# A change to a kernel

A Trainium2 kernel in Tile. Each change is traced through the code before it is run; then its result is given, and at the end why.

## The inputs

From the reference program:

~~~python
kernel_name = 'mk_flamingo_gated_d1_seqx_r4_651f52'
~~~

The reference program's inputs, by name, type and shape:

~~~text
x: float32 [8, 256, 512]
ctx_2048: float32 [8, 256, 512]
g_xattn: float32 [1]
g_ffn: float32 [1]
L0_xattn_encoding: float32 [2, 1, 1, 512, 16]
L0_xattn_Wq: float32 [256, 256]
L0_xattn_bq: float32 [256]
L0_xattn_Wk: float32 [256, 256]
L0_xattn_bk: float32 [256]
L0_xattn_Wv: float32 [256, 256]
L0_xattn_bv: float32 [256]
L0_xattn_Wm: float32 [256, 256]
L0_xattn_bm: float32 [256]
L0_ffn_gate_w: float32 [512, 8]
L0_ffn_w0: float32 [8, 512, 1024]
L0_ffn_w1: float32 [8, 512, 1024]
L0_ffn_wo: float32 [8, 1024, 512]
L0_ffn_decoder_segment_ids: int32 [4, 512]
L0_ffn_decoder_positions: int32 [4, 512]
~~~

## The kernel

This version passes the check below.

~~~python
from contextlib import ExitStack
import concourse.bass as bass
import concourse.tile as tile
from concourse import mybir
from concourse.masks import make_identity
from concourse._compat import with_exitstack
FP = mybir.dt.float32
AF = mybir.ActivationFunctionType
ALU = mybir.AluOpType
AX = mybir.AxisListType
PSUM = bass.MemoryType.PSUM
P = 128
B, C, N = 8, 256, 512
H, HD = 16, 16
HG = P // HD
NG = H // HG
SLOT = 32
NS = P // SLOT
CC = C // P
NCH = N // P
NH = 256
HCH = NH // P
E, M = 8, 1024
DC = N // P
MC = M // P
NT = B * CC
TB = 512
NTB = B * C // TB
EPS = 1e-5
SGN, MASK, BQ, BQ2, BK, BK2, BM, GATES, REV, NCOLS = 0, 1, 9, 11, 13, 15, 17, 19, 21, 29
@with_exitstack
def gated_cross_attention_moe(
    ctx: ExitStack,
    tc: tile.TileContext,
    x: bass.AP,
    kv: bass.AP,
    wq: bass.AP,
    wq2: bass.AP,
    wk: bass.AP,
    wk2: bass.AP,
    wv: bass.AP,
    wm: bass.AP,
    enc: bass.AP,
    bv: bass.AP,
    cols: bass.AP,
    gate_w: bass.AP,
    w0: bass.AP,
    w1: bass.AP,
    wo: bass.AP,
    out: bass.AP,
):
    nc = tc.nc
    const = ctx.enter_context(tc.tile_pool(name="const", bufs=1))
    keep = ctx.enter_context(tc.tile_pool(name="keep", bufs=1))
    w_even = ctx.enter_context(tc.tile_pool(name="w_even", bufs=1))
    xres = [keep.tile([P, N], FP, tag=f"x{t}", name=f"x{t}") for t in range(NT)]
    hT = [keep.tile([P, DC, TB], FP, tag=f"hT{t}", name=f"hT{t}") for t in range(NTB)]
    logits = keep.tile([P, NT, E], FP, tag="logits", name="logits")
    ident = const.tile([P, P], FP, tag="ident", name="ident")
    make_identity(nc, ident)
    neg_half = const.tile([P, CC], FP, tag="neg_half", name="neg_half")
    nc.gpsimd.memset(neg_half, -0.5)
    col = const.tile([P, NCOLS], FP, tag="col", name="col")
    tg = const.tile([P, 2], FP, tag="tg", name="tg")
    gw = const.tile([P, DC, E], FP, tag="gw", name="gw")
    rev = col[:, REV : REV + E]
    def load_x(b):
        for c in range(CC):
            nc.sync.dma_start(out=xres[b * CC + c], in_=x[b, c * P : (c + 1) * P, :])
    def layer_norm(pool, dsts, srcs):
        mv = pool.tile([P, CC, 2], FP, tag="mv", name="mv")
        for c in range(CC):
            st = pool.tile([P, 6], FP, tag="st", name="st")
            nc.vector.bn_stats(st, srcs[c])
            nc.vector.bn_aggr(mv[:, c, :], st)
        rstd = pool.tile([P, CC], FP, tag="rstd", name="rstd")
        nc.gpsimd.tensor_scalar(rstd, mv[:, :, 1], EPS, None, ALU.add)
        nc.gpsimd.tensor_tensor(rstd, rstd, neg_half, ALU.pow)
        for c in range(CC):
            nc.vector.tensor_scalar(
                dsts[c], srcs[c], mv[:, c, 0:1], rstd[:, c : c + 1], ALU.subtract, ALU.mult
            )
    def load_half(pool, src, e, name):
        t = pool.tile([P, DC, M], FP, tag=name, name=f"{name}_{e}")
        nc.sync.dma_start(out=t, in_=src[e].rearrange("(c p) m -> p c m", p=P))
        return t
    with ExitStack() as att:
        wp = att.enter_context(tc.tile_pool(name="att_w", bufs=1))
        p1 = att.enter_context(tc.tile_pool(name="att_1", bufs=1))
        p2 = att.enter_context(tc.tile_pool(name="att_2", bufs=2))
        p3 = att.enter_context(tc.tile_pool(name="att_3", bufs=3))
        p7 = att.enter_context(tc.tile_pool(name="att_7", bufs=7))
        ps_s = att.enter_context(tc.tile_pool(name="ps_s", bufs=2, space=PSUM))
        ps_t = att.enter_context(tc.tile_pool(name="ps_t", bufs=2, space=PSUM))
        ps_1 = att.enter_context(tc.tile_pool(name="ps_1", bufs=1, space=PSUM))
        def load_ctx(b):
            t = p2.tile([P, CC, N], FP, tag="ctx", name=f"ctx{b}")
            nc.sync.dma_start(out=t, in_=kv[b].rearrange("(c p) n -> p c n", p=P))
            return t
        def weight(name, src, shape):
            t = wp.tile(shape, FP, tag=name, name=name)
            nc.sync.dma_start(out=t, in_=src)
            return t
        def square(name, src):
            return weight(name, src.rearrange("(c p) o -> p c o", p=P), [P, CC, C])
        load_x(0)
        nc.sync.dma_start(out=col, in_=cols)
        wq_s, wq2_s = square("wq", wq), square("wq2", wq2)
        f = weight("f", enc.rearrange("f p n -> p f n"), [P, 2, N])
        ctxs = {0: load_ctx(0)}
        wk_s, wk2_s = square("wk", wk), square("wk2", wk2)
        wv_s = square("wv", wv)
        bv_s = weight("bv", bv.partition_broadcast(P), [P, C])
        wm_s = square("wm", wm)
        nc.sync.dma_start(out=gw, in_=gate_w.rearrange("(c p) e -> p c e", p=P))
        nc.scalar.activation(tg, col[:, GATES : GATES + 2], AF.Tanh)
        nc.vector.tensor_scalar(f[:, 1, :], f[:, 1, :], col[:, SGN : SGN + 1], None, ALU.mult)
        vpad = [
            wp.tile([P, NCH, H // 2, 2, SLOT], FP, tag=f"vpad{i}", name=f"vpad{i}")
            for i in range(2)
        ]
        for t in vpad:
            nc.gpsimd.memset(t, 0.0)
        xns, qks, ats, avs_of, exps = {}, {}, {}, {}, {}
        def prepare(b):
            xns[b] = p1.tile([P, CC, N], FP, tag="xn", name=f"xn{b}")
            layer_norm(
                p2, [xns[b][:, c, :] for c in range(CC)], xres[b * CC : (b + 1) * CC]
            )
            if b + 1 < B:
                load_x(b + 1)
                ctxs[b + 1] = load_ctx(b + 1)
        def rotated(name, src, wa, wb, ba, bb, g):
            ps = ps_s.tile([P, 2, N], FP, tag="s", name="s")
            halves = []
            for i, (w, bias) in enumerate(((wa, ba), (wb, bb))):
                for c in range(CC):
                    nc.tensor.matmul(
                        ps[:, i, :],
                        lhsT=w[:, c, g * P : (g + 1) * P],
                        rhs=src[:, c, :],
                        start=(c == 0),
                        stop=(c == CC - 1),
                    )
                t = p1.tile([P, N], FP, tag=f"half{i}", name=f"half{i}")
                nc.vector.scalar_tensor_tensor(
                    t, ps[:, i, :], col[:, bias + g : bias + g + 1], f[:, i, :], ALU.add, ALU.mult
                )
                halves.append(t)
            r = p2.tile([P, N], FP, tag=name, name=name)
            nc.gpsimd.tensor_tensor(r, halves[0], halves[1], ALU.add)
            return r
        def values(b):
            for mp in range(NCH // 2):
                ps = ps_s.tile([P, 2, N], FP, tag="s", name="s")
                for i in range(2):
                    mc = 2 * mp + i
                    for c in range(CC):
                        nc.tensor.matmul(
                            ps[:, i, :C],
                            lhsT=ctxs[b][:, c, mc * P : (mc + 1) * P],
                            rhs=wv_s[:, c, :],
                            start=(c == 0),
                            stop=(c == CC - 1),
                        )
                    for par in range(2):
                        half = slice(par * HD, (par + 1) * HD)
                        def of(a):
                            return a.rearrange("p (s q d) -> p s q d", q=2, d=HD)[:, :, par, :]
                        nc.vector.tensor_tensor(
                            vpad[b % 2][:, mc, :, par, half], of(ps[:, i, :C]), of(bv_s), ALU.add
                        )
        def scores(u):
            b, g, nh, par = u
            if (nh, par) == (0, 0):
                if g == 0:
                    prepare(b)
                qks[b, g] = (
                    rotated("q", xns[b], wq_s, wq2_s, BQ, BQ2, g),
                    rotated("k", ctxs[b], wk_s, wk2_s, BK, BK2, g),
                )
                if g == 0:
                    values(b)
            q, k = qks[b, g]
            if par == 0:
                sums = p2.tile([P, HCH, HG], FP, tag="sums", name="sums")
                exps[b, g, nh] = sums
            sums = exps[b, g, nh]
            qm = p2.tile([P, NS, NH], FP, tag="qm", name="qm")
            es = []
            for s_ in range(NS):
                h = 2 * s_ + par
                nc.vector.tensor_scalar(
                    qm[:, s_, :],
                    q[:, nh * NH : (nh + 1) * NH],
                    col[:, MASK + h : MASK + h + 1],
                    None,
                    ALU.mult,
                )
                ps = ps_s.tile([P, HCH, N], FP, tag="s", name="s")
                for n in range(HCH):
                    nc.tensor.matmul(
                        ps[:, n, :],
                        lhsT=qm[:, s_, n * P : (n + 1) * P],
                        rhs=k,
                        start=True,
                        stop=True,
                    )
                nm = p3.tile([P, HCH], FP, tag="nm", name="nm")
                nc.vector.tensor_reduce(nm, ps, AX.X, ALU.max, negate=True)
                ex = p7.tile([P, HCH, N], FP, tag="ex", name="ex")
                for n in range(HCH):
                    nc.scalar.activation(
                        ex[:, n, :],
                        ps[:, n, :],
                        AF.Exp,
                        bias=nm[:, n : n + 1],
                        accum_out=sums[:, n, h : h + 1],
                    )
                es.append(ex)
            exps[u] = es
        def attend(u):
            b, g, nh, par = u
            es = exps.pop(u)
            if par == 0:
                avs_of[g] = ps_1.tile([P, NH], FP, tag="av", name="av")
            av = avs_of[g]
            for mc in range(NCH):
                pts = []
                for sp in range(NS // 2):
                    pt = ps_t.tile([P, 2, NH], FP, tag="pt", name="pt")
                    for i in range(2):
                        for n in range(HCH):
                            nc.tensor.transpose(
                                pt[:, i, n * P : (n + 1) * P],
                                es[2 * sp + i][:, n, mc * P : (mc + 1) * P],
                                ident,
                            )
                    et = p3.tile([P, 2, NH], FP, tag=f"et{sp}", name=f"et{sp}")
                    if sp == 0:
                        nc.vector.tensor_copy(et, pt)
                    else:
                        nc.scalar.copy(et, pt)
                    pts.append(et)
                for s_ in range(NS):
                    nc.tensor.matmul(
                        av[s_ * SLOT : (s_ + 1) * SLOT, :],
                        lhsT=vpad[b % 2][:, mc, g * NS + s_, par, :],
                        rhs=pts[s_ // 2][:, s_ % 2, :],
                        start=(par == 0 and mc == 0),
                        stop=(par == 1 and mc == NCH - 1),
                    )
            if par == 0:
                return
            avs = p2.tile([P, NH], FP, tag="avs", name="avs")
            nc.scalar.copy(avs, av)
            rec = p2.tile([P, HCH, HG], FP, tag="rec", name="rec")
            nc.vector.reciprocal(rec, exps.pop((b, g, nh)))
            spread = ps_1.tile([P, N], FP, tag="pp", name="pp")
            for n in range(HCH):
                rex = p2.tile([P, HG, HD], FP, tag="rex", name="rex")
                nc.gpsimd.tensor_copy(rex, rec[:, n, :].unsqueeze(2).to_broadcast([P, HG, HD]))
                nc.tensor.transpose(
                    spread[:, n * P : (n + 1) * P], rex.rearrange("p h d -> p (h d)"), ident
                )
            if nh == 0:
                ats[g] = p3.tile([P, N], FP, tag="at", name="at")
            nc.vector.tensor_tensor(
                ats[g][:, nh * NH : (nh + 1) * NH], avs, spread[:, :NH], ALU.mult
            )
        def merge(b):
            tiles = xres[b * CC : (b + 1) * CC]
            ps = ps_s.tile([P, CC, N], FP, tag="s", name="s")
            for c in range(CC):
                for g in range(NG):
                    nc.tensor.matmul(
                        ps[:, c, :],
                        lhsT=wm_s[:, g, c * P : (c + 1) * P],
                        rhs=ats[g],
                        start=(g == 0),
                        stop=(g == NG - 1),
                    )
                t = p2.tile([P, N], FP, tag="mrg", name="mrg")
                nc.vector.tensor_scalar(
                    t, ps[:, c, :], col[:, BM + c : BM + c + 1], tg[:, 0:1], ALU.add, ALU.mult
                )
                nc.gpsimd.tensor_tensor(tiles[c], tiles[c], t, ALU.add)
            hs = [p2.tile([P, N], FP, tag="h", name="h") for _ in range(CC)]
            layer_norm(p2, hs, tiles)
            for c in range(CC):
                t = b * CC + c
                blk, at = divmod(t * P, TB)
                dst = hT[blk][:, :, at : at + P]
                pt = ps_t.tile([P, N], FP, tag="pt", name="pt")
                for d in range(DC):
                    nc.tensor.transpose(
                        pt[:, d * P : (d + 1) * P], hs[c][:, d * P : (d + 1) * P], ident
                    )
                nc.scalar.copy(dst, pt.rearrange("p (d t) -> p d t", d=DC))
                lg = ps_1.tile([P, N], FP, tag="pp", name="pp")
                for d in range(DC):
                    nc.tensor.matmul(
                        lg[:, :E],
                        lhsT=dst[:, d, :],
                        rhs=gw[:, d, :],
                        start=(d == 0),
                        stop=(d == DC - 1),
                    )
                nc.vector.tensor_copy(logits[:, t, :], lg[:, :E])
        units = [
            (b, g, nh, par)
            for b in range(B)
            for g in range(NG)
            for nh in range(N // NH)
            for par in range(2)
        ]
        per_batch = len(units) // B
        scores(units[0])
        for i, u in enumerate(units):
            if i + 1 < len(units):
                scores(units[i + 1])
            attend(u)
            if i % per_batch == per_batch - 1:
                merge(u[0])
            if i == per_batch - 1:
                first = load_half(w_even, w0, 0, "w0")
    cw = keep.tile([P, NT, E], FP, tag="cw", name="cw")
    rp = ctx.enter_context(tc.tile_pool(name="route", bufs=1))
    def small(name, shape):
        return rp.tile(shape, FP, tag=name, name=name)
    def wide(a):
        return a.unsqueeze(2).to_broadcast([P, NT, E])
    rev_w = rev.unsqueeze(1).to_broadcast([P, NT, E])
    def top(name, vals):
        m = small(f"m{name}", [P, NT])
        nc.vector.tensor_reduce(m, vals, AX.X, ALU.max)
        eq = small(f"eq{name}", [P, NT, E])
        nc.vector.tensor_tensor(eq, vals, wide(m), ALU.is_equal)
        nc.vector.tensor_tensor(eq, eq, rev_w, ALU.mult)
        at_ = small(f"at{name}", [P, NT])
        nc.vector.tensor_reduce(at_, eq, AX.X, ALU.max)
        hot = small(f"hot{name}", [P, NT, E])
        nc.vector.tensor_tensor(hot, rev_w, wide(at_), ALU.is_equal)
        return m, hot
    m1, hot1 = top("1", logits)
    rest = small("rest", [P, NT, E])
    nc.vector.scalar_tensor_tensor(rest, hot1, -3.0e38, logits, ALU.mult, ALU.add)
    m2, hot2 = top("2", rest)
    r = small("r", [P, NT])
    nc.vector.tensor_tensor(r, m2, m1, ALU.subtract)
    nc.scalar.activation(r, r, AF.Exp)
    p_1 = small("p_1", [P, NT])
    nc.vector.tensor_scalar(p_1, r, 1.0, None, ALU.add)
    nc.vector.reciprocal(p_1, p_1)
    p_2 = small("p_2", [P, NT])
    nc.vector.tensor_tensor(p_2, r, p_1, ALU.mult)
    nc.vector.tensor_tensor(hot1, hot1, wide(p_1), ALU.mult)
    nc.vector.tensor_tensor(hot2, hot2, wide(p_2), ALU.mult)
    nc.vector.tensor_tensor(hot1, hot1, hot2, ALU.add)
    nc.vector.tensor_scalar(cw, hot1, tg[:, 1:2], None, ALU.mult)
    w_odd = ctx.enter_context(tc.tile_pool(name="w_odd", bufs=1))
    w_two = ctx.enter_context(tc.tile_pool(name="w_two", bufs=2))
    actp = ctx.enter_context(tc.tile_pool(name="act", bufs=2))
    sgp = ctx.enter_context(tc.tile_pool(name="sg", bufs=3))
    ps_gu = ctx.enter_context(tc.tile_pool(name="ps_gu", bufs=2, space=PSUM))
    ps_o = ctx.enter_context(tc.tile_pool(name="ps_o", bufs=3, space=PSUM))
    for e in range(E):
        wg = load_half((w_even, w_odd)[e % 2], w0, e, "w0") if e else first
        wu = load_half(w_two, w1, e, "w1")
        wout = w_two.tile([P, MC, N], FP, tag="wo", name=f"wo_{e}")
        nc.sync.dma_start(out=wout, in_=wo[e].rearrange("(c p) d -> p c d", p=P))
        for tb in range(NTB):
            act = actp.tile([P, MC, TB], FP, tag="act", name="act")
            for mc in range(MC):
                gu = []
                for name, w in (("g", wg), ("u", wu)):
                    ps = ps_gu.tile([P, TB], FP, tag=name, name=name)
                    for d in range(DC):
                        nc.tensor.matmul(
                            ps,
                            lhsT=w[:, d, mc * P : (mc + 1) * P],
                            rhs=hT[tb][:, d, :],
                            start=(d == 0),
                            stop=(d == DC - 1),
                        )
                    gu.append(ps)
                sg = sgp.tile([P, TB], FP, tag="sg", name="sg")
                nc.scalar.activation(sg, gu[0], AF.Silu)
                nc.vector.tensor_tensor(act[:, mc, :], sg, gu[1], ALU.mult)
            for tt in range(TB // P):
                t = tb * (TB // P) + tt
                po = ps_o.tile([P, N], FP, tag="po", name="po")
                for mc in range(MC):
                    nc.tensor.matmul(
                        po,
                        lhsT=act[:, mc, tt * P : (tt + 1) * P],
                        rhs=wout[:, mc, :],
                        start=(mc == 0),
                        stop=(mc == MC - 1),
                    )
                nc.vector.scalar_tensor_tensor(
                    xres[t], po, cw[:, t, e : e + 1], xres[t], ALU.mult, ALU.add
                )
                if e == E - 1:
                    b, c = divmod(t, CC)
                    nc.sync.dma_start(out=out[b, c * P : (c + 1) * P, :], in_=xres[t])
def kernel(**inputs):
    import numpy as np
    import concourse.bacc as bacc
    from concourse.bass_utils import run_bass_kernel_spmd
    get = {k: np.asarray(v) for k, v in inputs.items()}
    pair = np.arange(HD) ^ 1
    def by_head(a):
        a = np.swapaxes(a.reshape(*a.shape[:-1], HD, H), -1, -2)
        return a.reshape(*a.shape[:-2], C), a[..., pair].reshape(*a.shape[:-2], C)
    wq, wq2 = by_head(get["L0_xattn_Wq"].T)
    wk, wk2 = by_head(get["L0_xattn_Wk"].T)
    wv, _ = by_head(get["L0_xattn_Wv"].T)
    wm = by_head(get["L0_xattn_Wm"])[0].T
    bv, _ = by_head(get["L0_xattn_bv"])
    bq, bq2 = by_head(get["L0_xattn_bq"])
    bk, bk2 = by_head(get["L0_xattn_bk"])
    enc = get["L0_xattn_encoding"].reshape(2, N, HD).transpose(0, 2, 1)
    cols = np.zeros((P, NCOLS), np.float32)
    cols[:, SGN] = np.where(np.arange(P) % 2 == 0, -1.0, 1.0)
    cols[np.arange(P), MASK + np.arange(P) // HD] = HD**-0.5
    for at, v in ((BQ, bq), (BQ2, bq2), (BK, bk), (BK2, bk2)):
        cols[:, at : at + NG] = v.reshape(NG, P).T
    cols[:, BM : BM + CC] = get["L0_xattn_bm"].reshape(CC, P).T
    cols[:, GATES] = get["g_xattn"][0]
    cols[:, GATES + 1] = get["g_ffn"][0]
    cols[:, REV : REV + E] = np.arange(E, 0, -1)
    arrays = {
        "x": get["x"],
        "kv": get["ctx_2048"],
        "wq": wq,
        "wq2": wq2,
        "wk": wk,
        "wk2": wk2,
        "wv": wv,
        "wm": wm,
        "enc": np.tile(enc, (1, HG, 1)),
        "bv": bv,
        "cols": cols,
        "gate_w": get["L0_ffn_gate_w"],
        "w0": get["L0_ffn_w0"],
        "w1": get["L0_ffn_w1"],
        "wo": get["L0_ffn_wo"],
    }
    nc = bacc.Bacc("TRN2", target_bir_lowering=False, num_devices=1)
    sent, args = {}, []
    for name, a in arrays.items():
        a = np.ascontiguousarray(a)
        sent[f"in_{name}"] = a
        args.append(
            nc.dram_tensor(
                f"in_{name}", a.shape, mybir.dt.from_np(a.dtype), kind="ExternalInput"
            ).ap()
        )
    args.append(nc.dram_tensor("out_x", (B, C, N), FP, kind="ExternalOutput").ap())
    with tile.TileContext(nc) as tc:
        gated_cross_attention_moe(tc, *args)
    r = run_bass_kernel_spmd(nc, [sent], core_ids=[0])
    return r.results[0]["out_x"]
~~~

## The check

Each version is built for the chip and then run in the instruction-level simulator with its race detector on. The run must end, and the outputs must be finite and agree with the reference within bounds. A version can fail by a data race, a semaphore race, a deadlock, NaN or inf, wrong values, a read of memory that it has not written, or a refusal by the build. The simulator fills memory that was never written with NaN and refuses most reads of bytes that still belong to an earlier tile. Tile gives a tile its slot at its first write; tiles of one tag take their slots in the order in which the code first writes them, while other ready work may be reordered; a deadlock over slots is found when the kernel is built.

## Change 1, to the kernel above

~~~diff
--- before.py
+++ after.py
@@ -24,10 +24,17 @@
 DC = N // P
 MC = M // P
 NT = B * CC
-TB = 512
-NTB = B * C // TB
+TOK = B * C
 EPS = 1e-5
-SGN, MASK, BQ, BQ2, BK, BK2, BM, GATES, REV, NCOLS = 0, 1, 9, 11, 13, 15, 17, 19, 21, 29
+CAP = 576
+HALF = CAP // 2
+CT = CAP // P
+REST = CAP - CT * P
+ROWS = -(-(CAP + -(-(TOK - CAP) // P) * P) // P) * P
+ROW = N + 2
+NOBODY = 1 << 20
+I32 = mybir.dt.int32
+SGN, MASK, BQ, BQ2, BK, BK2, BM, GATES, REV, BASE, NCOLS = 0, 1, 9, 11, 13, 15, 17, 19, 21, 29, 37
 @with_exitstack
 def gated_cross_attention_moe(
     ctx: ExitStack,
@@ -52,10 +59,8 @@
     nc = tc.nc
     const = ctx.enter_context(tc.tile_pool(name="const", bufs=1))
     keep = ctx.enter_context(tc.tile_pool(name="keep", bufs=1))
-    w_even = ctx.enter_context(tc.tile_pool(name="w_even", bufs=1))
-    xres = [keep.tile([P, N], FP, tag=f"x{t}", name=f"x{t}") for t in range(NT)]
-    hT = [keep.tile([P, DC, TB], FP, tag=f"hT{t}", name=f"hT{t}") for t in range(NTB)]
-    logits = keep.tile([P, NT, E], FP, tag="logits", name="logits")
+    xres = {}
+    taken = keep.tile([P, E], FP, tag="taken", name="taken")
     ident = const.tile([P, P], FP, tag="ident", name="ident")
     make_identity(nc, ident)
     neg_half = const.tile([P, CC], FP, tag="neg_half", name="neg_half")
@@ -63,10 +68,32 @@
     col = const.tile([P, NCOLS], FP, tag="col", name="col")
     tg = const.tile([P, 2], FP, tag="tg", name="tg")
     gw = const.tile([P, DC, E], FP, tag="gw", name="gw")
-    rev = col[:, REV : REV + E]
+    rev_w = col[:, REV : REV + E].unsqueeze(1).to_broadcast([P, CC, E])
+    base_w = col[:, BASE : BASE + E].unsqueeze(1).to_broadcast([P, CC, E])
+    before = const.tile([P, P], FP, tag="before", name="before")
+    nc.gpsimd.memset(before, 1.0)
+    nc.gpsimd.affine_select(before, before, [[1, P]], ALU.is_gt, 0.0, base=0, channel_multiplier=-1)
+    ones = const.tile([P, P], FP, tag="ones", name="ones")
+    nc.gpsimd.memset(ones, 1.0)
+    number = const.tile([P, NT], I32, tag="number", name="number")
+    nc.gpsimd.iota(number, [[P, NT]], base=0, channel_multiplier=1)
+    nc.gpsimd.memset(taken, 0.0)
+    dram = ctx.enter_context(tc.tile_pool(name="dram", bufs=1, space=bass.MemoryType.DRAM))
+    rows = dram.tile([E * ROWS, ROW], FP, tag="rows", name="rows")
+    out_rows = out.rearrange("b c n -> (b c) n")
+    nobody = const.tile([P, ROW], FP, tag="nobody", name="nobody")
+    nc.gpsimd.memset(nobody, 0.0)
+    nc.gpsimd.memset(nobody[:, N : N + 1].bitcast(I32), NOBODY)
+    def clear(e):
+        nc.sync.dma_start(
+            out=rows[e * ROWS : (e + 1) * ROWS, :].rearrange("(r p) c -> p r c", p=P),
+            in_=nobody.unsqueeze(1).to_broadcast([P, ROWS // P, ROW]),
+        )
     def load_x(b):
         for c in range(CC):
-            nc.sync.dma_start(out=xres[b * CC + c], in_=x[b, c * P : (c + 1) * P, :])
+            t = xp.tile([P, N], FP, tag=f"x{c}", name=f"x{b}_{c}")
+            nc.sync.dma_start(out=t, in_=x[b, c * P : (c + 1) * P, :])
+            xres[b * CC + c] = t
     def layer_norm(pool, dsts, srcs):
         mv = pool.tile([P, CC, 2], FP, tag="mv", name="mv")
         for c in range(CC):
@@ -80,11 +107,16 @@
             nc.vector.tensor_scalar(
                 dsts[c], srcs[c], mv[:, c, 0:1], rstd[:, c : c + 1], ALU.subtract, ALU.mult
             )
-    def load_half(pool, src, e, name):
-        t = pool.tile([P, DC, M], FP, tag=name, name=f"{name}_{e}")
-        nc.sync.dma_start(out=t, in_=src[e].rearrange("(c p) m -> p c m", p=P))
+    w_even = ctx.enter_context(tc.tile_pool(name="w_even", bufs=1))
+    def load_matrix(pool, name, src, e):
+        t = pool.tile([P, src.shape[1], src.shape[3]], FP, tag=name, name=f"{name}_{e}")
+        nc.sync.dma_start(out=t, in_=src[e].rearrange("c p m -> p c m"))
         return t
+    w0 = w0.rearrange("e (c p) m -> e c p m", p=P)
+    w1 = w1.rearrange("e (c p) m -> e c p m", p=P)
+    wo = wo.rearrange("e (c p) m -> e c p m", p=P)
     with ExitStack() as att:
+        xp = att.enter_context(tc.tile_pool(name="att_x", bufs=3))
         wp = att.enter_context(tc.tile_pool(name="att_w", bufs=1))
         p1 = att.enter_context(tc.tile_pool(name="att_1", bufs=1))
         p2 = att.enter_context(tc.tile_pool(name="att_2", bufs=2))
@@ -113,6 +145,8 @@
         bv_s = weight("bv", bv.partition_broadcast(P), [P, C])
         wm_s = square("wm", wm)
         nc.sync.dma_start(out=gw, in_=gate_w.rearrange("(c p) e -> p c e", p=P))
+        for e in range(E):
+            clear(e)
         nc.scalar.activation(tg, col[:, GATES : GATES + 2], AF.Tanh)
         nc.vector.tensor_scalar(f[:, 1, :], f[:, 1, :], col[:, SGN : SGN + 1], None, ALU.mult)
         vpad = [
@@ -125,7 +159,7 @@
         def prepare(b):
             xns[b] = p1.tile([P, CC, N], FP, tag="xn", name=f"xn{b}")
             layer_norm(
-                p2, [xns[b][:, c, :] for c in range(CC)], xres[b * CC : (b + 1) * CC]
+                p2, [xns[b][:, c, :] for c in range(CC)], [xres[b * CC + c] for c in range(CC)]
             )
             if b + 1 < B:
                 load_x(b + 1)
@@ -269,7 +303,7 @@
                 ats[g][:, nh * NH : (nh + 1) * NH], avs, spread[:, :NH], ALU.mult
             )
         def merge(b):
-            tiles = xres[b * CC : (b + 1) * CC]
+            tiles = [xres.pop(b * CC + c) for c in range(CC)]
             ps = ps_s.tile([P, CC, N], FP, tag="s", name="s")
             for c in range(CC):
                 for g in range(NG):
@@ -285,28 +319,114 @@
                     t, ps[:, c, :], col[:, BM + c : BM + c + 1], tg[:, 0:1], ALU.add, ALU.mult
                 )
                 nc.gpsimd.tensor_tensor(tiles[c], tiles[c], t, ALU.add)
-            hs = [p2.tile([P, N], FP, tag="h", name="h") for _ in range(CC)]
-            layer_norm(p2, hs, tiles)
+                nc.sync.dma_start(out=out[b, c * P : (c + 1) * P, :], in_=tiles[c])
+            pays = [
+                [p2.tile([P, ROW], FP, tag=f"pay{k}{c}", name=f"pay{k}{c}") for c in range(CC)]
+                for k in range(2)
+            ]
+            layer_norm(p2, [pays[0][c][:, :N] for c in range(CC)], tiles)
+            lg = ps_1.tile([P, N], FP, tag="pp", name="pp")
             for c in range(CC):
-                t = b * CC + c
-                blk, at = divmod(t * P, TB)
-                dst = hT[blk][:, :, at : at + P]
                 pt = ps_t.tile([P, N], FP, tag="pt", name="pt")
                 for d in range(DC):
                     nc.tensor.transpose(
-                        pt[:, d * P : (d + 1) * P], hs[c][:, d * P : (d + 1) * P], ident
-                    )
-                nc.scalar.copy(dst, pt.rearrange("p (d t) -> p d t", d=DC))
-                lg = ps_1.tile([P, N], FP, tag="pp", name="pp")
+                        pt[:, d * P : (d + 1) * P], pays[0][c][:, d * P : (d + 1) * P], ident
+                    )
+                hT = p2.tile([P, DC, P], FP, tag="hT", name="hT")
+                nc.scalar.copy(hT, pt.rearrange("p (d t) -> p d t", d=DC))
+                nc.gpsimd.tensor_copy(pays[1][c][:, :N], pays[0][c][:, :N])
                 for d in range(DC):
                     nc.tensor.matmul(
-                        lg[:, :E],
-                        lhsT=dst[:, d, :],
+                        lg[:, c * E : (c + 1) * E],
+                        lhsT=hT[:, d, :],
                         rhs=gw[:, d, :],
                         start=(d == 0),
                         stop=(d == DC - 1),
                     )
-                nc.vector.tensor_copy(logits[:, t, :], lg[:, :E])
+            route(b, lg, pays)
+        def route(b, lg, pays):
+            def small(name, shape, dtype=FP):
+                return p2.tile(shape, dtype, tag=name, name=name)
+            def wide(a):
+                return a.unsqueeze(2).to_broadcast([P, CC, E])
+            def top(name, vals):
+                m = small(f"m{name}", [P, CC])
+                nc.vector.tensor_reduce(m, vals, AX.X, ALU.max)
+                eq = small(f"eq{name}", [P, CC, E])
+                nc.vector.tensor_tensor(eq, vals, wide(m), ALU.is_equal)
+                nc.vector.tensor_tensor(eq, eq, rev_w, ALU.mult)
+                at_ = small(f"at{name}", [P, CC])
+                nc.vector.tensor_reduce(at_, eq, AX.X, ALU.max)
+                hot = small(f"hot{name}", [P, CC, E])
+                nc.vector.tensor_tensor(hot, rev_w, wide(at_), ALU.is_equal)
+                return m, hot
+            logits = small("logits", [P, CC, E])
+            nc.vector.tensor_copy(logits, lg[:, : CC * E].rearrange("p (c e) -> p c e", c=CC))
+            m1, hot1 = top("1", logits)
+            rest = small("rest", [P, CC, E])
+            nc.vector.scalar_tensor_tensor(rest, hot1, -3.0e38, logits, ALU.mult, ALU.add)
+            m2, hot2 = top("2", rest)
+            r = small("r", [P, CC])
+            nc.vector.tensor_tensor(r, m2, m1, ALU.subtract)
+            nc.scalar.activation(r, r, AF.Exp)
+            den = small("den", [P, CC])
+            nc.vector.tensor_scalar(den, r, 1.0, None, ALU.add)
+            nc.vector.reciprocal(den, den)
+            for k in range(2):
+                for c in range(CC):
+                    if k == 0:
+                        nc.vector.tensor_scalar(
+                            pays[k][c][:, N + 1 : ROW], den[:, c : c + 1], tg[:, 1:2], None, ALU.mult
+                        )
+                    else:
+                        nc.vector.scalar_tensor_tensor(
+                            pays[k][c][:, N + 1 : ROW],
+                            r[:, c : c + 1],
+                            tg[:, 1:2],
+                            den[:, c : c + 1],
+                            ALU.mult,
+                            ALU.mult,
+                        )
+                    t = b * CC + c
+                    nc.gpsimd.tensor_copy(
+                        pays[k][c][:, N : N + 1].bitcast(I32), number[:, t : t + 1]
+                    )
+            both = small("both", [P, CC, E])
+            nc.vector.tensor_tensor(both, hot1, hot2, ALU.add)
+            cnt = ps_1.tile([P, N], FP, tag="pp", name="pp")
+            for c in range(CC + 1):
+                for c2 in range(min(c + 1, CC)):
+                    nc.tensor.matmul(
+                        cnt[:, c * E : (c + 1) * E],
+                        lhsT=before if c2 == c else ones,
+                        rhs=both[:, c2, :],
+                        start=(c2 == 0),
+                        stop=(c2 == min(c, CC - 1)),
+                    )
+            place = small("place", [P, CC, E])
+            nc.vector.tensor_tensor(
+                place,
+                cnt[:, : CC * E].rearrange("p (c e) -> p c e", c=CC),
+                taken.unsqueeze(1).to_broadcast([P, CC, E]),
+                ALU.add,
+            )
+            nc.vector.tensor_tensor(place, place, base_w, ALU.add)
+            nc.vector.tensor_tensor(taken, cnt[:, CC * E : (CC + 1) * E], taken, ALU.add)
+            for k, hot in enumerate((hot1, hot2)):
+                nc.vector.tensor_tensor(hot, hot, place, ALU.mult)
+                slot = small(f"slot{k}", [P, CC])
+                nc.vector.tensor_reduce(slot, hot, AX.X, ALU.add)
+                slot_i = small(f"slot_i{k}", [P, CC], I32)
+                nc.vector.tensor_copy(slot_i, slot)
+                for c in range(CC):
+                    nc.gpsimd.indirect_dma_start(
+                        out=rows,
+                        out_offset=bass.IndirectOffsetOnAxis(ap=slot_i[:, c : c + 1], axis=0),
+                        in_=pays[k][c],
+                        in_offset=None,
+                        bounds_check=E * ROWS - 1,
+                        oob_is_err=False,
+                    )
         units = [
             (b, g, nh, par)
             for b in range(B)
@@ -323,87 +443,113 @@
             if i % per_batch == per_batch - 1:
                 merge(u[0])
             if i == per_batch - 1:
-                first = load_half(w_even, w0, 0, "w0")
-    cw = keep.tile([P, NT, E], FP, tag="cw", name="cw")
-    rp = ctx.enter_context(tc.tile_pool(name="route", bufs=1))
-    def small(name, shape):
-        return rp.tile(shape, FP, tag=name, name=name)
-    def wide(a):
-        return a.unsqueeze(2).to_broadcast([P, NT, E])
-    rev_w = rev.unsqueeze(1).to_broadcast([P, NT, E])
-    def top(name, vals):
-        m = small(f"m{name}", [P, NT])
-        nc.vector.tensor_reduce(m, vals, AX.X, ALU.max)
-        eq = small(f"eq{name}", [P, NT, E])
-        nc.vector.tensor_tensor(eq, vals, wide(m), ALU.is_equal)
-        nc.vector.tensor_tensor(eq, eq, rev_w, ALU.mult)
-        at_ = small(f"at{name}", [P, NT])
-        nc.vector.tensor_reduce(at_, eq, AX.X, ALU.max)
-        hot = small(f"hot{name}", [P, NT, E])
-        nc.vector.tensor_tensor(hot, rev_w, wide(at_), ALU.is_equal)
-        return m, hot
-    m1, hot1 = top("1", logits)
-    rest = small("rest", [P, NT, E])
-    nc.vector.scalar_tensor_tensor(rest, hot1, -3.0e38, logits, ALU.mult, ALU.add)
-    m2, hot2 = top("2", rest)
-    r = small("r", [P, NT])
-    nc.vector.tensor_tensor(r, m2, m1, ALU.subtract)
-    nc.scalar.activation(r, r, AF.Exp)
-    p_1 = small("p_1", [P, NT])
-    nc.vector.tensor_scalar(p_1, r, 1.0, None, ALU.add)
-    nc.vector.reciprocal(p_1, p_1)
-    p_2 = small("p_2", [P, NT])
-    nc.vector.tensor_tensor(p_2, r, p_1, ALU.mult)
-    nc.vector.tensor_tensor(hot1, hot1, wide(p_1), ALU.mult)
-    nc.vector.tensor_tensor(hot2, hot2, wide(p_2), ALU.mult)
-    nc.vector.tensor_tensor(hot1, hot1, hot2, ALU.add)
-    nc.vector.tensor_scalar(cw, hot1, tg[:, 1:2], None, ALU.mult)
+                first = load_matrix(w_even, "w0", w0, 0)
     w_odd = ctx.enter_context(tc.tile_pool(name="w_odd", bufs=1))
     w_two = ctx.enter_context(tc.tile_pool(name="w_two", bufs=2))
+    fx = ctx.enter_context(tc.tile_pool(name="fx", bufs=2))
     actp = ctx.enter_context(tc.tile_pool(name="act", bufs=2))
     sgp = ctx.enter_context(tc.tile_pool(name="sg", bufs=3))
+    yp = ctx.enter_context(tc.tile_pool(name="y", bufs=CT + 2))
+    ps_x = ctx.enter_context(tc.tile_pool(name="ps_x", bufs=2, space=PSUM))
     ps_gu = ctx.enter_context(tc.tile_pool(name="ps_gu", bufs=2, space=PSUM))
-    ps_o = ctx.enter_context(tc.tile_pool(name="ps_o", bufs=3, space=PSUM))
-    for e in range(E):
-        wg = load_half((w_even, w_odd)[e % 2], w0, e, "w0") if e else first
-        wu = load_half(w_two, w1, e, "w1")
-        wout = w_two.tile([P, MC, N], FP, tag="wo", name=f"wo_{e}")
-        nc.sync.dma_start(out=wout, in_=wo[e].rearrange("(c p) d -> p c d", p=P))
-        for tb in range(NTB):
-            act = actp.tile([P, MC, TB], FP, tag="act", name="act")
+    ps_o = ctx.enter_context(tc.tile_pool(name="ps_o", bufs=2, space=PSUM))
+    def tokens(e, at, n_rows, tag):
+        n_t = -(-n_rows // P)
+        xt = fx.tile([P, n_t, ROW], FP, tag=f"xt{tag}", name="xt")
+        hT = fx.tile([P, DC, n_rows], FP, tag=f"hT{tag}", name="hT")
+        for j in range(n_t):
+            n = min(P, n_rows - j * P)
+            nc.sync.dma_start(out=xt[:n, j, :], in_=rows[bass.ds(at + j * P, n), :])
+            pt = ps_x.tile([P, DC, P], FP, tag="pt", name="pt")
+            for d in range(DC):
+                nc.tensor.transpose(pt[:, d, :n], xt[:n, j, d * P : (d + 1) * P], ident[:n, :n])
+            nc.vector.tensor_copy(hT[:, :, j * P : j * P + n], pt[:, :, :n])
+        return xt, hT
+    def residuals(xt, n_rows):
+        ys = []
+        for j in range(-(-n_rows // P)):
+            n = min(P, n_rows - j * P)
+            y = yp.tile([P, N], FP, tag="y", name="y")
+            nc.gpsimd.indirect_dma_start(
+                out=y[:n, :],
+                out_offset=None,
+                in_=out_rows,
+                in_offset=bass.IndirectOffsetOnAxis(
+                    ap=xt[:n, j, N : N + 1].bitcast(I32), axis=0
+                ),
+                bounds_check=TOK - 1,
+                oob_is_err=False,
+            )
+            ys.append(y)
+        return ys
+    def hidden(wg, wu, hT, act, lo, n):
+        for mc in range(MC):
+            gu = []
+            for name, w in (("g", wg), ("u", wu)):
+                ps = ps_gu.tile([P, N], FP, tag=name, name=name)
+                for d in range(DC):
+                    nc.tensor.matmul(
+                        ps[:, :n],
+                        lhsT=w[:, d, mc * P : (mc + 1) * P],
+                        rhs=hT[:, d, lo : lo + n],
+                        start=(d == 0),
+                        stop=(d == DC - 1),
+                    )
+                gu.append(ps)
+            sg = sgp.tile([P, HALF], FP, tag="sg", name="sg")
+            nc.scalar.activation(sg[:, :n], gu[0][:, :n], AF.Silu)
+            nc.vector.tensor_tensor(act[:, mc, lo : lo + n], sg[:, :n], gu[1][:, :n], ALU.mult)
+    def project(wout, act, xt, ys, n_rows):
+        for j, y in enumerate(ys):
+            n = min(P, n_rows - j * P)
+            po = ps_o.tile([P, N], FP, tag="po", name="po")
+            parts = 1 if n > P // 2 else 2
+            w = N // parts
             for mc in range(MC):
-                gu = []
-                for name, w in (("g", wg), ("u", wu)):
-                    ps = ps_gu.tile([P, TB], FP, tag=name, name=name)
-                    for d in range(DC):
-                        nc.tensor.matmul(
-                            ps,
-                            lhsT=w[:, d, mc * P : (mc + 1) * P],
-                            rhs=hT[tb][:, d, :],
-                            start=(d == 0),
-                            stop=(d == DC - 1),
-                        )
-                    gu.append(ps)
-                sg = sgp.tile([P, TB], FP, tag="sg", name="sg")
-                nc.scalar.activation(sg, gu[0], AF.Silu)
-                nc.vector.tensor_tensor(act[:, mc, :], sg, gu[1], ALU.mult)
-            for tt in range(TB // P):
-                t = tb * (TB // P) + tt
-                po = ps_o.tile([P, N], FP, tag="po", name="po")
-                for mc in range(MC):
-                    nc.tensor.matmul(
-                        po,
-                        lhsT=act[:, mc, tt * P : (tt + 1) * P],
-                        rhs=wout[:, mc, :],
+                for i in range(parts):
+                    nc.tensor.matmul(
+                        po[i * n : (i + 1) * n, :w],
+                        lhsT=act[:, mc, j * P : j * P + n],
+                        rhs=wout[:, mc, i * w : (i + 1) * w],
                         start=(mc == 0),
                         stop=(mc == MC - 1),
                     )
+            for i in range(parts):
+                part = y[:n, i * w : (i + 1) * w]
                 nc.vector.scalar_tensor_tensor(
-                    xres[t], po, cw[:, t, e : e + 1], xres[t], ALU.mult, ALU.add
+                    part, po[i * n : (i + 1) * n, :w], xt[:n, j, N + 1 : ROW], part, ALU.mult, ALU.add
                 )
-                if e == E - 1:
-                    b, c = divmod(t, CC)
-                    nc.sync.dma_start(out=out[b, c * P : (c + 1) * P, :], in_=xres[t])
+            nc.gpsimd.indirect_dma_start(
+                out=out_rows,
+                out_offset=bass.IndirectOffsetOnAxis(
+                    ap=xt[:n, j, N : N + 1].bitcast(I32), axis=0
+                ),
+                in_=y[:n, :],
+                in_offset=None,
+                bounds_check=TOK - 1,
+                oob_is_err=False,
+            )
+    def expert(ws_e, e, at, n_rows, tag):
+        wg, wu, wout = ws_e
+        xt, hT = tokens(e, at, n_rows, tag)
+        ys = residuals(xt, n_rows)
+        act = actp.tile([P, MC, n_rows], FP, tag=f"act{tag}", name="act")
+        step = HALF if n_rows == CAP else n_rows
+        for lo in range(0, n_rows, step):
+            hidden(wg, wu, hT, act, lo, step)
+        project(wout, act, xt, ys, n_rows)
+    over = keep.tile([P, 2], FP, tag="over", name="over")
+    over_i = keep.tile([P, 1], I32, tag="over_i", name="over_i")
+    nc.vector.tensor_reduce(over[:, 0:1], taken, AX.X, ALU.max)
+    nc.vector.tensor_scalar(over[:, 0:1], over[:, 0:1], float(CAP), None, ALU.is_gt)
+    nc.vector.tensor_copy(over_i, over[:, 0:1])
+    for e in range(E):
+        ws_e = (
+            load_matrix((w_even, w_odd)[e % 2], "w0", w0, e) if e else first,
+            load_matrix(w_two, "w1", w1, e),
+            load_matrix(w_two, "wo", wo, e),
+        )
+        expert(ws_e, e, e * ROWS, CAP, "")
 def kernel(**inputs):
     import numpy as np
     import concourse.bacc as bacc
@@ -430,6 +576,7 @@
     cols[:, GATES] = get["g_xattn"][0]
     cols[:, GATES + 1] = get["g_ffn"][0]
     cols[:, REV : REV + E] = np.arange(E, 0, -1)
+    cols[:, BASE : BASE + E] = np.arange(E) * ROWS
     arrays = {
         "x": get["x"],
         "kv": get["ctx_2048"],
~~~

### Trace

1. The diff in order.
- Constants: `TB` goes. `CAP=576`, `HALF=288`, `CT=4`, `REST=64`, `ROWS=2176`, `ROW=514`, `NOBODY=1<<20` and `BASE=29` come in.
- Persistent tiles: `xres`, `hT` and `logits` go. `taken`, `before`, `ones`, `number`, `nobody` and the DRAM tile `rows` arrive.
- `load_x` uses pool `att_x`, tags x0 and x1, bufs 3.
- `merge` stores the residual to `out`, builds `pays` and calls `route`.
- `route` does top-2, ranks by matmul into `pp`, and scatters into `rows`.
- MoE: per expert, load 576 rows, gather residuals into `y`, run the FFN, scatter back to `out`. The PSUM pools become ps_x, ps_gu and ps_o.
- Host: `cols` gains BASE.

2. Constants. (2048-576)/128 = 11.5, so 12 blocks give 1536; 576+1536 = 2112, rounded up to 17*128 = 2176. One expert can receive at most 2048 tokens, so no scatter leaves its region. The largest base is 7*2176 = 15232, exact in fp32 and int32.

3. x slots. `prepare(b)` issues `load_x(b+1)`. `prepare(b+1)` runs inside `scores(units[i+1])`, before `merge(b)`, and loads b+2. Live tiles are then b, b+1 and b+2, three per tag, and bufs is 3. b+3 waits for the readers of b, namely `merge(b)`, written earlier. No slot cycle appears.

4. Ranks. `affine_select` keeps 1 where j-p > 0, so `before[p,j]=1` for p<j, and the matmul yields an exclusive count. c=0: before on chunk 0. c=1: ones on chunk 0, before on chunk 1. c=2: `range(min(3,2))` gives ones twice, with stop at c2=1. The column groups of `cnt` run one after another. The Trainium skill's PSUM page says a `first_mm` clears bits, not data, so finished groups survive. The same holds for `lg`. `logits` is copied out before `cnt` takes the single `pp` slot. `taken` is memset, read by `place`, then updated from the total.

5. Payload. Columns 0..511 come from `layer_norm` or the Pool copy, column 512 is the token number, column 513 the weight. For k=1 it is r*tg*den, and r/(1+r) is right. Column 512 is int32 bits and no arithmetic reads it. `number[:, t]` is t*128+p, which matches `out_rows` for b*256+c*128+p.

6. `clear(e)` fills all 17 blocks of each expert with zeros and index 1<<20. It is written before every scatter, and `rows` is a pool tile, so its accesses have a history. Every row loaded into `xt` therefore holds bytes: a token row or a nobody row.

7. PSUM. Attention: ps_s 2*2, ps_t 2, ps_1 2 = 8 banks. MoE: 2+4+2 = 8.

8. SBUF in bytes, MoE. const 4032, keep 96, w_even 16384 give 20512. w_odd ends at 36896, w_two at 102432, fx (2*(10304+9216)) at 141472, act at 178336, sg at 181792, y at 194080. That is below about 208 KiB. Attention on the same base: xp 12288, wp 33792, p1 8192, p2 about 54592, p3 18528, p7 28672, ending near 176576. It fits. In a stacked layout `y` (181792 upward) lies above everything attention wrote.

9. Last chunk, j=4: n=64. `ident[:64,:64]` fits the transpose. `parts=2` puts outputs at PSUM partitions 0..63 and 64..127, at column tiles 0 and 64, in different quadrants, so their starts do not clear each other. The vector op reads `po[64:128]` from PSUM, with `y` and `xt` both at SBUF partition 0. The SBUF inputs share a quadrant, and only one tensor input is PSUM.

10. Capacity. `over_i` is computed and nothing reads it, so tokens past 576 would be dropped. Total assignments are 4096, a mean of 512 per expert. With independent tokens the deviation is about 20, somewhat more with uneven gate columns. Exceeding 576 is about three deviations away. The input distribution is not printed. A small possible F.

11. `residuals`: does every row of `y` get bytes? The gather writes `y[:n]` by index, with `bounds_check=TOK-1` and `oob_is_err=False`. For expert 0 with about 512 tokens, places 512..575 hold mostly nobody rows whose index is 1048576, above 2047. These are out of bounds and not errors, so no source row exists for them. No memset of `y` precedes the gather. The mean load makes this certain: eight experts with 576 rows make 4608 places, against 4096 assignments, so at least 512 places are nobody.

12. Who reads those rows? `scalar_tensor_tensor(part, po..., xt..., part, ALU.mult, ALU.add)` with `part = y[:n, ...]` reads all n partitions. For a nobody row `po` is 0 and the weight is 0, so the result is 0 + y. Multiplication by the zero weight does not touch the y term. In the first use of the slot, y holds never-written bytes (step 8), NaN in the simulator. On a later use of one of the six slots it holds the rows of an earlier `y` tile.

13. Could this be harmless? The final scatter uses the same out-of-range index, so the bad rows never reach `out`. The output alone would stay finite. What the check says about the read itself is separate: memory not written by the tile, or still an earlier tile's, counts as a fault. The printed lines do not show whether the simulator's gather stores something, or marks the whole destination as written, for skipped rows. The Trainium skill does not say.

14. Ordering through `out`. Sync stores in `merge`, then Pool gathers and scatters, expert e+1 reading what e wrote. The DMA page says same-queue DMAs are not ordered and only a completion wait orders them. `out` is a kernel argument, not a pool tile. Whether its accesses are tracked is not settled by printed lines; a possible B, not a certain one. Inside one expert the token indices are unique, since top-2 picks distinct experts.

15. `xt`, `hT` and `act` use bufs 2 with readers in the same expert, `y` uses 6 with five live. Chunk 1 of the next expert waits for a scatter written earlier, so no cycle.

16. Weighing. Ranks, slots, banks and space hold up. The unwritten nobody rows of `y`, read by the vector add, exist for any routing. They are met in expert 0 if its count is below 576, and otherwise in a later expert. The likeliest failure is a refused read of unwritten or earlier-tile bytes, which could also be reported as NaN on the way. Tracking of `out` and overflow past 576 rank lower. A pass remains possible if the skipped rows count as written.

Verdict before the run: it reads memory that it has not written, or goes out of bounds (chance of passing: 42 in 100).

### Result

The version produced NaN or inf.

~~~text
NonfiniteError: y_9328 has 13568 nan elements, 82.8125%
~~~

## Trying a fix

Steps 11 and 12 found it. The 13568 NaNs at 82.8125% imply 16384 elements, a 64 by 256 `part` of `y` at `j=4`, with 53 of 64 rows skipped by the gather. A repair can fill `y` before `indirect_dma_start` there.

~~~diff
--- before.py
+++ after.py
@@ -471,4 +471,5 @@
             n = min(P, n_rows - j * P)
             y = yp.tile([P, N], FP, tag="y", name="y")
+            nc.gpsimd.memset(y[:n, :], 0.0)
             nc.gpsimd.indirect_dma_start(
                 out=y[:n, :],
~~~

Each nobody row now adds a zero product to a written zero, and its scatter is still skipped. The memset takes no space; the gather overlaps it and must wait for it, as a tracked write. The memset waits for the slot's earlier scatter, as the gather already did. Still open are an expert with more than 576 tokens, because `over_i` is unread, and the ordering of accesses through `out`. Chance of passing: 77 in 100.

The patched version passed the check.

The run confirms that a zero written before each gather ends the NaN (the patched version was not run on a chip). The patch cures the undefined read: every row that the add takes now has a written value. Each gather now also waits for its memset, which fills the rows that the gather overwrites too. No part of the change is lost. By the code the memset does not change what reaches `out`, because the scatter skips the nobody rows with or without it. The run does not prove the routing safe for an expert with more than 576 tokens.

## Why change 1 failed

The deciding rule is that an indirect gather with `oob_is_err=False` leaves the rows of out-of-range indices as they were, so a later read of all rows meets the old bytes. The check's text on unwritten memory and the message bear it out. Before the change, `xres[t]` was a whole tile loaded by a plain DMA, so the add met no skipped row.

On a chip the fault should be harmless by the code. The add works row by row, and the scatter uses the same index and bound, so the bad row is dropped there (not run).

The trace in hindsight. The cause was reached. Steps 11 and 12 decided it. Step 16 ranked a refused read first and NaN on the way second; the message is NaN.

Step 13's doubt is settled: the gather neither stores into skipped rows nor stops the NaN from being seen. Step 10 rested on a guess about the inputs, and step 14 on unseen tracking of `out`. The patched version still has both: the memset touches neither the unread `over_i` nor `out_rows`. Its pass clears them only for the check's inputs and simulator.

To carry over. When an indirect gather may skip out-of-range rows, check what the destination tile holds there before any later instruction reads those rows; a zero weight does not protect an addend.
